# A change to a kernel

A Trainium2 kernel in raw Bass. Each change is traced through the code before it is run; then its result is given, and at the end why.

## The inputs

From the reference program:

~~~python
kernel_name = 'mk_audio_tower_d2_tok_audfeat4096_r4_3700bc'
~~~

The reference program's inputs, by name, type and shape:

~~~text
x: float32 [16, 64, 2048]
L0_tok_conv_in_w: float32 [128, 64, 7]
L0_tok_dw_w: float32 [128, 1, 5]
L0_tok_dw_b: float32 [128]
L0_tok_pw_w: float32 [128, 128, 1]
L0_tok_gn1_w: float32 [128]
L0_tok_gn1_b: float32 [128]
L0_tok_gn2_w: float32 [128]
L0_tok_gn2_b: float32 [128]
L0_attn_Wq: float32 [4096, 1024]
L0_attn_Wk: float32 [1024, 1024]
L0_attn_Wv: float32 [1024, 1024]
L0_attn_Wo: float32 [1024, 4096]
L0_ffn_route_w: float32 [8, 1024]
L0_ffn_A: float32 [8, 16, 1024]
L0_ffn_Bw: float32 [8, 1024, 16]
L1_ffn_W: float32 [1024, 1024]
L1_ffn_b: float32 [1024]
L1_ffn_Wq: float32 [256, 1024]
L1_ffn_Wk: float32 [256, 1024]
L1_ffn_A: float32 [8, 16, 1024]
L1_ffn_Bm: float32 [8, 1024, 16]
~~~

## The kernel

This version passes the check below. Parts that the changes do not touch are left out, as marked.

~~~python
from contextlib import ExitStack
import concourse.bass as bass
from concourse import mybir
F32 = mybir.dt.float32
F32R = mybir.dt.float32r
I32 = mybir.dt.int32
ALU = mybir.AluOpType
ACT = mybir.ActivationFunctionType
AX = mybir.AxisListType
P = 128
NB = 16
C_IN = 64
T_IN = 2048
L = 1024
KT = L // P
BANK = 512
# ... lines 17 to 22 left out
RSQRT_LINKS = 3 + NEWTON * 3
class Links:
    def __init__(self, engine, sem, base):
        self.engine, self.sem, self.base, self.n = engine, sem, base, 0
    def __call__(self, ins):
        self.n += 1
        ins.then_inc(self.sem, 1)
        self.engine.wait_ge(self.sem, self.base + self.n)
def rsqrt(e, y, v, t, link):
    link(e.tensor_scalar(t.bitcast(I32), v.bitcast(I32), 1, None, ALU.logical_shift_right))
    link(e.tensor_scalar(y.bitcast(I32), t.bitcast(I32), -1.0, float(RSQRT_SEED), ALU.mult, ALU.add))
    link(e.tensor_scalar(v, v, -0.5, None, ALU.mult))
    for _ in range(NEWTON):
        link(e.tensor_tensor(t, y, y, ALU.mult))
        link(e.tensor_tensor(t, t, v, ALU.mult))
        link(e.scalar_tensor_tensor(out=y, in0=t, scalar=1.5, in1=y, op0=ALU.add, op1=ALU.mult))
def row(ap3, i):
    return ap3[:, bass.ds(i, 1), :].rearrange("p a n -> p (a n)")
def early(i, n):
    return isinstance(i, int) and i < n
def prime(nc, sems):
    with nc.Block() as block:
        @block.sync
        def _(sp):
            for s in sems:
                sp.sem_inc(s, 1)
def after(engine, sem, count):
    if not early(count, 1):
        engine.wait_ge(sem, count + 1)
def setup_constants(nc, ctx, ident, ones_mean):
    filled = ctx.enter_context(nc.semaphore("const_filled"))
    with nc.Block() as block:
        @block.gpsimd
        def _(pool):
            pool.memset(ident[:, :], 1.0).then_inc(filled, 1)
# ... lines 58 to 62 left out
def conv_stage(nc, h, ident, ones_mean, x, conv_w, dw_w, chan, pw_wT):
# ... lines 64 to 68 left out
    with ExitStack() as ctx:
        def sb(name, shape, dt=F32):
            return ctx.enter_context(nc.sbuf_tensor(name, shape, dt))
        def sem(name):
            return ctx.enter_context(nc.semaphore(name))
# ... lines 74 to 92 left out
        st = [sb(f"cv_st{n}", [P, 4, 6]) for n in range(2)]
        mv = sb("cv_mv", [P, 2, 2])
        mean, dev, var, tmp, rstd, scale, shift = (
# ... lines 96 to 101 left out
        xhi_done, xlo_done = sem("cv_xhi_done"), sem("cv_xlo_done")
# ... lines 103 to 124 left out
        with nc.Block() as block:
            @block.sync
            def _(sp_):
# ... lines 128 to 130 left out
                def body(it, par, on):
                    if not on(0):
                        return
                    if not early(it, 2):
                        sp_.wait_ge(xlo_done, it - 1)
# ... lines 136 to 140 left out
            def _(pool):
# ... lines 142 to 146 left out
                def split_in(i, par):
                    pool.wait_ge(xhi_done, i + 1)
                    if not early(i, 2):
                        pool.wait_ge(conv_done, (i - 1) * NCH)
                    pool.tensor_tensor(x_lo[par][:, :], x_in[par][:, :], x_hi[par][:, :].bitcast(F32),
                                       ALU.subtract).then_inc(xlo_done, 1)
                def body(it, par, on):
# ... lines 154 to 163 left out
                    if on(1):
# ... lines 165 to 168 left out
                        pool.tensor_scalar(tap_0[:, :], gv[:, 0:T2, 0], dww[:, 0:1], ch[:, 0:1],
                                           ALU.mult, ALU.add).then_inc(tap_done, 1)
                steps(pool, body)
            @block.scalar
            def _(act):
# ... lines 174 to 176 left out
                def split_in(i, par):
# ... lines 178 to 180 left out
                    act.copy(x_hi[par][:, :], x_in[par][:, :]).then_inc(xhi_done, 1)
                def body(it, par, on):
# ... lines 183 to 185 left out
                    def evacuate(c):
# ... lines 187 to 189 left out
                        act.copy(raw[par][:, c * BANK:(c + 1) * BANK], cp[:, c, :]).then_inc(raw_done, 1)
# ... lines 191 to 206 left out
                    if on(3):
                        act.activation(row(h, it - 3), pp[:, :, :], ACT.Gelu,
                                       bias=shift[:, 1:2], scale=scale[:, 1:2]).then_inc(gelu2, 1)
                    if on(1):
                        act.activation(g[:, DW_PAD:DW_PAD + T_IN], raw[1 - par][:, :], ACT.Gelu,
                                       bias=shift[:, 0:1], scale=scale[:, 0:1]).then_inc(gelu1, 1)
                steps(act, body)
            @block.vector
            def _(dve):
# ... lines 216 to 237 left out
                def tail(it):
# ... lines 239 to 246 left out
                    dve.tensor_tensor(shift[:, :], gamma_beta[:, :, 1], tmp[:, :], ALU.subtract).then_inc(coef, 1)
# ... lines 248 to 273 left out
            def _(pe):
                pe.wait_ge(w_lo_done, 1)
                def conv(i, par, c):
                    if not early(i, 1):
                        pe.wait_ge(raw_done, (i - 1) * NCH + c + 1)
                    if c == 0:
                        pe.wait_ge(xhi_done, i + 1)
# ... lines 281 to 285 left out
                    if c == 0:
                        pe.wait_ge(xlo_done, i + 1)
                    for q in range(PAIRS):
                        w = slice(q * P, (q + 1) * P)
                        cols = slice(c * BANK + 2 * q, (c + 1) * BANK + 2 * q)
                        last = pe.matmul(cp[:, c, :], cw_hi[:, w], x_lo[par][:, cols], start=False, stop=(q == PAIRS - 1))
                    last.then_inc(conv_done, 1)
                def average(it, on, which):
                    if early(it, 1):
                        return
                    if which == 0:
# ... lines 297 to 300 left out
                        if not early(it, 2):
# ... lines 302 to 304 left out
                    src = mv[:, :, 0] if which == 0 else dev[:, :]
                    pe.matmul(sp[:, 0:2], ones_mean[:, :], src, start=True, stop=True).then_inc(mean_mm, 1)
                def pointwise(i):
                    pe.wait_ge(ylo_done, i + 1)
                    if not early(i, 1):
                        pe.wait_ge(gelu2, i)
                    for c in range(2):
                        cols = slice(c * BANK, (c + 1) * BANK)
# ... lines 313 to 330 left out
HEADS = 4
KV = 8
D = 128
QUARTERS = 4
QB = NB // QUARTERS
# ... lines 336 to 342 stand in the diff
    with ExitStack() as ctx:
        def sb(name, shape, dt=F32):
            return ctx.enter_context(nc.sbuf_tensor(name, shape, dt))
        def sem(name):
            return ctx.enter_context(nc.semaphore(name))
        def psum(name):
            return ctx.enter_context(nc.psum_tensor(name, [P, BANK], F32))
# ... lines 350 to 363 left out
        o_hi = sb("at_ohi", [P, HEADS * P], F32R)
        o_lo = sb("at_olo", [P, HEADS * P], F32R)
        cs = sb("at_cs", [P, 2, P])
        turned = sb("at_turned", [P, QT])
# ... lines 368 to 374 stand in the diff
        total = sb("at_total", [P, HEADS])
        rtotal = sb("at_rtotal", [P, HEADS])
        proj = ctx.enter_context(nc.psum_tensor("at_proj", [P, 2, BANK], F32))
        sc = [psum(f"at_sc{i}") for i in range(2)]
        tp = psum("at_tp")
        ov = psum("at_ov")
        out = ctx.enter_context(nc.psum_tensor("at_out", [P, 2, BANK], F32))
        rope_in = sem("at_rope_in")
        w_staged = [sem(f"at_w_staged{i}") for i in range(2)]
        o_staged = [sem(f"at_o_staged{i}") for i in range(2)]
# ... lines 385 to 390 stand in the diff
        proj_done, roped, vT_done = sem("at_proj_done"), sem("at_roped"), sem("at_vT_done")
        rope_mul = sem("at_rope_mul")
        v_turned, v_done = sem("at_v_turned"), sem("at_v_done")
        sc_done, top_done, ntop_done = sem("at_sc_done"), sem("at_top_done"), sem("at_ntop_done")
        exp_done, rtotal_done, probs_done = sem("at_exp_done"), sem("at_rtotal_done"), sem("at_probs_done")
# ... lines 396 to 402 stand in the diff
        def steps(e, first, step):
            first()
            step(0, -1, 1, False, 2, False)
            def quarter(qt, more):
                with e.Fori(0, KV // 2 - 1) as pair:
                    step(qt, pair * 2, 0, True, 2, False)
# ... lines 409 to 415 stand in the diff
            return qt * KV + g
        def tile_at(s, j):
            return s * TILES + j
        def wrapped(g):
            return g % KV if isinstance(g, int) else g
# ... lines 421 to 435 left out
        def before_turn(g, nxt):
            return isinstance(g, int) and g == KV - 2 and nxt == 2
        assert TILES % 2 == 0 and HEADS % 2 == 0
        with nc.Block() as block:
# ... lines 440 to 442 left out
            def _(sp):
                def load_w(s, g, j):
                    src = w_qkv[bass.ds(wrapped(g), 1), j, :, :].rearrange("a p n -> (a p) n")
                    sp.dma_start(w_stage[j % 2][:, :], src).then_inc(w_staged[j % 2], 16)
                def load_o(s, g, r):
                    src = w_o[bass.ds(wrapped(g), 1), r, :, :].rearrange("a p n -> (a p) n")
                    sp.dma_start(o_stage[r % 2][:, :], src).then_inc(o_staged[r % 2], 16)
                def first():
                    sp.dma_start(cs[:, :, :], rope).then_inc(rope_in, 16)
# ... lines 452 to 455 left out
                    after(sp, wlo_done, 1)
                    load_w(0, 0, 2)
                def step(qt, g, par, att, nxt, turn):
                    s = head_at(qt, g)
                    for what in splits(att, nxt):
                        if what[0] == "w":
                            ahead, j = what[1] + (what[2] + 2) // TILES, (what[2] + 2) % TILES
# ... lines 463 to 465 left out
                        else:
                            r, ahead = (what[1] + 2) % HEADS, (what[1] + 2) // HEADS
# ... lines 468 to 481 left out
            def _(pool):
                def split_w(n, j):
                    after(pool, whi_done, n + 1)
                    pool.tensor_tensor(w_lo[j % 2][:, :], w_stage[j % 2][:, :], w_hi[j % 2][:, :].bitcast(F32),
                                       ALU.subtract).then_inc(wlo_done, 1)
# ... lines 487 to 497 left out
            def _(act):
                def split_w(s, j):
# ... lines 500 to 502 left out
                    act.copy(w_hi[j % 2][:, :], w_stage[j % 2][:, :]).then_inc(whi_done, 1)
                def split_o(s, r):
# ... lines 505 to 507 left out
                    act.copy(wo_hi[:, r, :], o_stage[r % 2][:, :]).then_inc(wohi_done, 1)
                def normalize(qt, b):
                    after(act, norm, (qt + 1) * NORM_LINKS)
                    if b >= 2:
                        after(act, turned_in, qt * UNITS + 2 * b - 2)
                    act.activation(xn[b % 2][:, :], row(h, qt * QB + b), ACT.Identity,
                                   bias=shift[:, b:b + 1], scale=rstd[:, b:b + 1]).then_inc(normed, 1)
                def x_out(qt, b):
                    for c in range(2):
                        after(act, turned_in, qt * UNITS + 2 * b + c + 1)
                        act.copy(x_hi[:, c * KT // 2:(c + 1) * KT // 2, b * P:(b + 1) * P],
                                 proj[:, c, :].rearrange("p (k t) -> p k t", t=P)).then_inc(xhi_done, 1)
# ... lines 520 to 529 left out
                def soft(n, b):
                    after(act, ntop_done, n + 1)
                    after(act, pT_mm, n)
                    for r in range(HEADS):
                        last = act.activation(probs[:, r, :], sc[b % 2][:, r * P:(r + 1) * P], ACT.Exp,
                                              bias=ntop[:, r:r + 1], scale=SCALE, accum_out=total[:, r:r + 1])
# ... lines 536 to 550 left out
                def step(qt, g, par, att, nxt, turn):
# ... lines 552 to 575 left out
                    elif att:
# ... lines 577 to 605 left out
                    if before_turn(g, nxt):
                        normalize(qt + 1, 0)
                        normalize(qt + 1, 1)
                steps(act, first, step)
            @block.vector
            def _(dve):
                def norm_stats(qt, link, b):
                    for c in range(2):
                        link(dve.bn_stats(st[:, b, c, :], row(h, qt * QB + b)[:, c * BANK:(c + 1) * BANK]))
                def norm_coefficients(link):
                    for b in range(QB):
# ... lines 617 to 624 stand in the diff
                    for c in range(2):
                        after(dve, xhi_done, qt * UNITS + 2 * b + c + 1)
                        tiles, cols = slice(c * KT // 2, (c + 1) * KT // 2), slice(b * P, (b + 1) * P)
                        dve.tensor_tensor(x_lo[:, tiles, cols], proj[:, c, :].rearrange("p (k t) -> p k t", t=P),
                                          x_hi[:, tiles, cols].bitcast(F32), ALU.subtract).then_inc(xlo_done, 1)
                def first():
                    link = Links(dve, norm, 1)
# ... lines 632 to 637 stand in the diff
                    n = s * ROPED + (j if j == 0 else j - 1)
                    src = proj[:, j % 2, :]
                    dst = kT[par][:, :] if j == 0 else qT[par][:, j - 2, :]
                    HD = D // 2
                    def cols(ap):
                        return ap.rearrange("p (b t) -> p b t", t=P)
                    def table(which, rows):
                        return cs[rows, which:which + 1, :].to_broadcast([HD if rows != slice(0, P) else P, QB, P])
                    after(dve, proj_done, tile_at(s, j) + 1)
                    after(dve, roped, n)
                    dve.tensor_tensor(cols(dst), cols(src), table(0, slice(0, P)), ALU.mult)\
                       .then_inc(rope_mul, 1)
                    low, high = slice(0, HD), slice(HD, P)
                    dve.tensor_tensor(cols(turned[low, :]), cols(src[high, :]), table(1, high), ALU.mult)\
                       .then_inc(rope_mul, 1)
                    dve.tensor_tensor(cols(turned[high, :]), cols(src[low, :]), table(1, low), ALU.mult)\
                       .then_inc(rope_mul, 1)
                    after(dve, rope_mul, n * 3 + 3)
                    dve.tensor_tensor(dst, dst, turned[:, :], ALU.add).then_inc(roped, 1)
                def top_of(n, b):
# ... lines 658 to 661 left out
                    dve.tensor_scalar(ntop[:, :], top[:, :], -SCALE, None, ALU.mult).then_inc(ntop_done, 1)
                def normalize(n):
                    after(dve, exp_done, n + 1)
                    dve.reciprocal(rtotal[:, :], total[:, :]).then_inc(rtotal_done, 1)
                    after(dve, rtotal_done, n + 1)
                    dve.tensor_tensor(probs[:, :, :], probs[:, :, :],
                                      rtotal[:, :].rearrange("p (r a) -> p r a", a=1).to_broadcast([P, HEADS, P]),
                                      ALU.mult).then_inc(probs_done, 1)
# ... lines 670 to 672 left out
                def add(qt, n, b, nxt):
                    after(dve, out_mm, n + 1)
                    hb = row(h, qt * QB + b)
                    dve.tensor_tensor(hb, hb, out_banks(b, nxt)[:, :, :].rearrange("p a n -> p (a n)"), ALU.add).then_inc(added, 1)
# ... lines 677 to 685 stand in the diff
                        normalize(n)
                        top_of(n + 1, 1)
                        x_low(qt + 1, 1)
                        normalize(n + 1)
                        x_low(qt + 1, 2)
                        x_low(qt + 1, 3)
                    elif att:
                        top_of(n, 0)
                        normalize(n)
                    if nxt:
                        rope_out(s + 1, 1 - par, 0)
                    if att:
                        if not turn:
# ... lines 699 to 701 left out
                            normalize(n + 1)
                        top_of(n + 2, 2)
                        o_split(n)
                        normalize(n + 2)
                    if nxt:
                        rope_out(s + 1, 1 - par, 2)
                    if att:
                        if not nxt:
                            low_o(dve, s, 3, wolo_dve)
                        top_of(n + 3, 3)
                        o_split(n + 1)
# ... lines 713 to 740 stand in the diff
                steps(dve, first, step)
            @block.tensor
            def _(pe):
                def turn_rows(qt, *batches):
                    for b in batches:
                        after(pe, normed, qt * QB + b + 1)
                        for c in range(2):
                            if b > 0:
                                after(pe, xlo_done, qt * UNITS + 2 * b + c - 1)
                            for k in range(KT // 2):
                                at = (c * KT // 2 + k) * P
                                last = pe.transpose(proj[:, c, k * P:(k + 1) * P], xn[b % 2][:, at:at + P],
                                                    ident[:, :])
                            last.then_inc(turned_in, 1)
                def project(qt, s, g, j):
                    after(pe, wlo_done, tile_at(s, j) + 1)
                    if j == 0:
                        after(pe, xlo_done, (qt + 1) * UNITS)
# ... lines 759 to 763 left out
                    for k in range(KT):
                        w = slice(k * P, (k + 1) * P)
# ... lines 766 to 769 left out
                def scores(s, n, par, b):
                    if b == 0:
                        after(pe, roped, (s + 1) * ROPED)
                    cols = slice(b * P, (b + 1) * P)
# ... lines 774 to 777 left out
                def turn_probs(s, n, b):
# ... lines 779 to 783 left out
                    for r in range(HEADS):
                        last = pe.transpose(tp[:, r * P:(r + 1) * P], probs[:, r, :], ident[:, :])
# ... lines 786 to 845 left out
GROUP = 4
class Rows:
    LINKS = 3 + RSQRT_LINKS + 1
    def __init__(self, nc, ctx, name, h, ident):
        def sb(n, shape, dt=F32):
            return ctx.enter_context(nc.sbuf_tensor(f"{name}_{n}", shape, dt))
        def sem(n):
            return ctx.enter_context(nc.semaphore(f"{name}_{n}"))
        self.h, self.ident = h, ident
        self.xn = sb("xn", [P, L])
        self.x_hi = [sb(f"xhi{i}", [P, KT, P], F32R) for i in range(2)]
        self.x_lo = [sb(f"xlo{i}", [P, KT, P], F32R) for i in range(2)]
        self.st = sb("st", [P, GROUP, 2, 6])
        self.mv = sb("mv", [P, GROUP, 2])
        self.var, self.tmp, self.root = (sb(n, [P, GROUP]) for n in ("var", "tmp", "root"))
        self.rstd, self.shift = sb("rstd", [P, GROUP]), sb("shift", [P, GROUP])
        self.dummy = sb("dummy", [P, 1])
        self.tp = ctx.enter_context(nc.psum_tensor(f"{name}_tp", [P, 2, BANK], F32))
        self.norm = sem("norm")
        self.normed = sem("normed")
        self.turned = sem("turned")
        self.hi_done = sem("xhi_done")
        self.lo_done = sem("xlo_done")
        self.sems = [self.norm, self.normed, self.turned, self.hi_done, self.lo_done]
    def stats(self, dve, group, tiles):
        for i in tiles:
            hb = row(self.h, group * GROUP + i)
            for c in range(2):
                last = dve.bn_stats(self.st[:, i, c, :], hb[:, c * BANK:(c + 1) * BANK])
        if GROUP - 1 in tiles:
            self.coefficients(dve, group, last)
    def coefficients(self, dve, group, last):
        link = Links(dve, self.norm, group * self.LINKS + 1)
        link(last)
        dve.memset(self.dummy[:, :], 0.0)
        for i in range(GROUP):
            last = dve.bn_aggr(self.mv[:, i, :], self.st[:, i, :, :])
        link(last)
        link(dve.tensor_scalar(self.var[:, :], self.mv[:, :, 1], EPS, None, ALU.add))
        rsqrt(dve, self.root[:, :], self.var[:, :], self.tmp[:, :], link)
        after(dve, self.normed, group * GROUP)
        dve.tensor_copy(self.rstd[:, :], self.root[:, :])
        link(dve.scalar_tensor_tensor(out=self.shift[:, :], in0=self.mv[:, :, 0], scalar=-1.0,
                                      in1=self.root[:, :], op0=ALU.mult, op1=ALU.mult))
        assert link.n == self.LINKS
    def normalize(self, act, group, i):
        t = group * GROUP + i
        after(act, self.norm, (group + 1) * self.LINKS)
        after(act, self.turned, t)
        act.activation(self.xn[:, :], row(self.h, t), ACT.Identity,
                       bias=self.shift[:, i:i + 1], scale=self.rstd[:, i:i + 1]).then_inc(self.normed, 1)
    def turn(self, pe, t):
        after(pe, self.normed, t + 1)
        after(pe, self.lo_done, t)
        for k in range(KT):
            last = pe.transpose(self.tp[:, k // 4, (k % 4) * P:(k % 4 + 1) * P],
                                self.xn[:, k * P:(k + 1) * P], self.ident[:, :])
        last.then_inc(self.turned, 1)
    def high(self, act, t, par, used, count):
        after(act, self.turned, t + 1)
# ... lines 906 to 912 left out
def tile_steps(e, before, body, finish):
    GROUPS = NB // GROUP
    def group(g, first, last):
        for i in range(GROUP):
            body(g, i, g * GROUP + i, lambda k: not (first and i + k < 0 or last and i + k >= GROUP))
    before()
    group(0, True, False)
    with e.Fori(1, GROUPS - 1) as g:
        group(g, False, False)
    group(GROUPS - 1, False, True)
    finish()
def landing(nc, ctx, name, shape):
# ... lines 925 to 930 stand in the diff
        self.name, self.src, self.n = name, src, src.shape[1]
        self.chunks = -(-self.n // self.CHUNK)
        self.raw, self.lo = landing(nc, ctx, f"{name}_lo", [P, self.n])
        self.landed = [ctx.enter_context(nc.semaphore(f"{name}_landed{c}")) for c in range(self.chunks)]
    def add_high(self, nc, ctx):
        self.hi = ctx.enter_context(nc.sbuf_tensor(f"{self.name}_hi", [P, self.n], F32R))
        self.hi_done = ctx.enter_context(nc.semaphore(f"{self.name}_hi_done"))
        self.lo_done = ctx.enter_context(nc.semaphore(f"{self.name}_lo_done"))
        return self
    def cols(self, c):
        return slice(c * self.CHUNK, min(self.n, (c + 1) * self.CHUNK))
# ... lines 942 to 960 left out
class ScreenTables:
    def __init__(self, nc, ctx, f_dram, c_dram):
        f_raw, self.f_hi = landing(nc, ctx, "sc_fhi", [P, KT // 2, L])
        c_raw, self.c_hi = landing(nc, ctx, "sc_chi", [P, KT // 2, HALF])
        self.landed = ctx.enter_context(nc.semaphore("sc_tables_landed"))
        self.rounded = ctx.enter_context(nc.semaphore("sc_tables_rounded"))
        def pair(ap, k):
            return ap[:, k:k + 2, :].rearrange("p k n -> p (k n)")
        self.chunks = [(self.f_hi[:, k, :], f_raw[:, k, :], f_dram[:, k * L:(k + 1) * L])
                       for k in range(KT // 2)]
        self.chunks += [(pair(self.c_hi, k), pair(c_raw, k), c_dram[:, k * HALF:(k + 2) * HALF])
                        for k in range(0, KT // 2, 2)]
    def load(self, sp):
        for _, raw, src in self.chunks:
            sp.dma_start(raw, src).then_inc(self.landed, 16)
    def round(self, pool):
# ... lines 977 to 983 stand in the diff
        def sem(name):
# ... lines 985 to 991 stand in the diff
        atf = sb("mx_atf", [P, 1])
        weight = sb("mx_weight", [P, EXPERTS])
        numbers = sb("mx_numbers", [P, EXPERTS])
        wh = sb("mx_wh", [P, ER])
        wt_hi = sb("mx_wthi", [P, P], F32R)
        wt_lo = sb("mx_wtlo", [P, P], F32R)
        pj = ctx.enter_context(nc.psum_tensor("mx_pj", [P, BANK], F32))
        wt = ctx.enter_context(nc.psum_tensor("mx_wt", [P, BANK], F32))
        out = ctx.enter_context(nc.psum_tensor("mx_out", [P, 2, BANK], F32))
        numbers_in, pj_done, route = sem("mx_numbers_in"), sem("mx_pj_done"), sem("mx_route")
        wh_done, wt_mm, wthi_done, wtlo_done = sem("mx_wh_done"), sem("mx_wt_mm"), sem("mx_wthi"), sem("mx_wtlo")
        out_mm, added = sem("mx_out_mm"), sem("mx_added")
        prime(nc, rows.sems + [pj_done, route, wh_done, wt_mm, wthi_done, wtlo_done, out_mm, added])
        ROUTE_LINKS = 5
        with nc.Block() as block:
            @block.sync
            def _(sp):
                ar.load(sp)
                sp.dma_start(numbers[:, :], experts).then_inc(numbers_in, 16)
                b.load(sp)
                tables.load(sp)
            @block.gpsimd
            def _(pool):
                tables.round(pool)
            @block.scalar
            def _(act):
                def before():
                    ar.high(act)
                    rows.normalize(act, 0, 0)
                    rows.high(act, 0, 0, pj_done, 0)
                    rows.normalize(act, 0, 1)
                    b.high(act)
                def body(g, i, t, on):
# ... lines 1025 to 1027 left out
                    after(act, out_mm, t)
                    act.copy(wt_hi[:, :], wt[:, 0:P]).then_inc(wthi_done, 1)
                    if on(2):
                        rows.normalize(act, g + (i + 2) // GROUP, (i + 2) % GROUP)
                tile_steps(act, before, body, lambda: None)
# ... lines 1033 to 1039 stand in the diff
                    dve.wait_ge(numbers_in, 16)
                def route_of(t):
                    after(dve, pj_done, t + 1)
                    link = Links(dve, route, t * ROUTE_LINKS + 1)
# ... lines 1044 to 1049 left out
                    link(dve.tensor_scalar(weight[:, :], numbers[:, :], atf[:, :], best[:, 0:1],
                                           ALU.is_equal, ALU.mult))
                    assert link.n == ROUTE_LINKS
                    after(dve, wt_mm, t)
                    dve.tensor_tensor(wh[:, :].rearrange("p (e r) -> p e r", r=RANK),
                                      pj[:, 0:ER].rearrange("p (e r) -> p e r", r=RANK),
                                      weight[:, :].rearrange("p (e a) -> p e a", a=1).to_broadcast([P, EXPERTS, RANK]),
                                      ALU.mult).then_inc(wh_done, 1)
                def add(t):
                    after(dve, out_mm, t + 1)
                    hb = row(h, t)
                    dve.tensor_tensor(hb, hb, out[:, :, :].rearrange("p a n -> p (a n)"), ALU.add).then_inc(added, 1)
                def body(g, i, t, on):
                    route_of(t)
                    if on(1):
                        rows.low(dve, t + 1, (i + 1) % 2)
                    if on(-1):
                        add(t - 1)
# ... lines 1068 to 1075 stand in the diff
                def before():
                    rows.turn(pe, 0)
                    ar.ready(pe)
                    b.ready(pe)
                def outputs(t):
                    after(pe, wtlo_done, t + 1)
                    after(pe, added, t)
                    for c in range(2):
                        w = slice(c * BANK, (c + 1) * BANK)
# ... lines 1085 to 1088 left out
                def body(g, i, t, on):
# ... lines 1090 to 1092 left out
                    for k in range(KT):
                        w = slice(k * ROUTED, (k + 1) * ROUTED)
# ... lines 1095 to 1104 left out
                    pe.transpose(wt[:, 0:P], wh[:, :], ident[:, :]).then_inc(wt_mm, 1)
                tile_steps(pe, before, body, lambda: outputs(NB - 1))
# ... lines 1107 to 1109 left out
def screen(nc, h, ident, tables, rstd, shift, flag, weights):
    with ExitStack() as ctx:
        def sb(name, shape, dt=F32):
            return ctx.enter_context(nc.sbuf_tensor(name, shape, dt))
        def sem(name):
            return ctx.enter_context(nc.semaphore(name))
        f_hi, c_hi = tables.f_hi, tables.c_hi
        xn = [sb(f"sc_xn{i}", [P, L]) for i in range(2)]
        folded = [sb(f"sc_folded{i}", [P, 2, BANK]) for i in range(2)]
        x_hi = [sb(f"sc_xhi{i}", [P, KT, QT], F32R) for i in range(2)]
        squares = [sb(f"sc_sq{i}", [P, 2, BANK]) for i in range(2)]
        power = [sb(f"sc_pw{i}", [P, KT // 2, QT], F32R) for i in range(2)]
        st = sb("sc_st", [P, QB, 2, 6])
        mv = sb("sc_mv", [P, NB, 2])
        var, tmp = sb("sc_var", [P, QB]), sb("sc_tmp", [P, QB])
# ... lines 1125 to 1131 left out
        norm, normed, turned, hi_done = sem("sc_norm"), sem("sc_normed"), sem("sc_turned"), sem("sc_hi_done")
# ... lines 1133 to 1135 left out
        NORM_LINKS = 3 + RSQRT_LINKS + 1
        FT = KT // 2
        with nc.Block() as block:
# ... lines 1139 to 1143 left out
            def _(dve):
                def stats(qt, b):
                    for c in range(2):
                        last = dve.bn_stats(st[:, b, c, :], h[:, qt * QB + b, c * BANK:(c + 1) * BANK])
                    if b < QB - 1:
                        return
                    link = Links(dve, norm, qt * NORM_LINKS)
                    these = slice(qt * QB, (qt + 1) * QB)
                    link(last)
                    for b in range(QB):
                        last = dve.bn_aggr(mv[:, qt * QB + b, :], st[:, b, :, :])
                    link(last)
                    link(dve.tensor_scalar(var[:, :], mv[:, these, 1], EPS, None, ALU.add))
                    rsqrt(dve, rstd[:, these], var[:, :], tmp[:, :], link)
                    link(dve.scalar_tensor_tensor(out=shift[:, these], in0=mv[:, these, 0], scalar=-1.0,
                                                  in1=rstd[:, these], op0=ALU.mult, op1=ALU.mult))
                    assert link.n == NORM_LINKS
                def fold(qt, b):
                    t = qt * QB + b
                    dve.wait_ge(normed, t + 1)
                    if t >= 2:
                        dve.wait_ge(turned, t - 1)
# ... lines 1166 to 1186 left out
                dve.wait_ge(topped, NB)
# ... lines 1188 to 1196 left out
            def _(act):
                def rows(qt, b):
                    t = qt * QB + b
                    act.wait_ge(norm, (qt + 1) * NORM_LINKS)
                    if t >= 2:
                        act.wait_ge(fold_done, t - 1)
                    act.activation(xn[t % 2][:, :], h[:, t, :], ACT.Identity,
                                   bias=shift[:, t:t + 1], scale=rstd[:, t:t + 1]).then_inc(normed, 1)
                def high(qt, b):
                    t = qt * QB + b
                    act.wait_ge(turned, t + 1)
# ... lines 1208 to 1236 left out
            def _(pe):
                def turn(qt, b):
# ... lines 1239 to 1245 left out
                    last.then_inc(turned, 1)
# ... lines 1247 to 1271 left out
                pe.wait_ge(tables.rounded, len(tables.chunks))
# ... lines 1273 to 1281 left out
                pe.transpose(tp[0:1, 0, 0:P], least[:, :], ident[:, :]).then_inc(least_t, 1)
# ... lines 1283 to 1287 left out
def delay_average(nc, ctx, h, ident, f_dram, g_dram, lags, rstd, shift):
    def sb(name, shape, dt=F32):
        return ctx.enter_context(nc.sbuf_tensor(name, shape, dt))
    fwd, inv = sb("da_fwd", [P, KT, L]), sb("da_inv", [P, KT, L])
    lag_row = sb("da_lags", [P, L])
    xn, corr, spread, one = (sb(f"da_{n}", [P, L]) for n in ("xn", "corr", "spread", "one"))
# ... lines 1294 to 1301 left out
    tables = ctx.enter_context(nc.semaphore("da_tables"))
# ... lines 1303 to 1310 left out
    def sync(sp):
        sp.dma_start(fwd[:, :, :].rearrange("p k n -> p (k n)"), f_dram).then_inc(tables, 16)
        sp.dma_start(inv[:, :, :].rearrange("p k n -> p (k n)"), g_dram).then_inc(tables, 16)
        sp.dma_start(lag_row[:, :], lags).then_inc(tables, 16)
    def scalar(act):
        act.wait_ge(cleared, 1)
        with act.Fori(0, NB) as t:
            turn(act, t, "xn", lambda: act.activation(
                xn[:, :], row(h, t), ACT.Identity,
                bias=shift[:, bass.ds(t, 1)], scale=rstd[:, bass.ds(t, 1)]))
# ... lines 1321 to 1329 left out
    def vector(dve):
        dve.wait_ge(tables, 48)
# ... lines 1332 to 1367 left out
            turn(dve, t, "added", lambda: dve.tensor_tensor(
                row(h, t), row(h, t), mm[:, :, :].rearrange("p a n -> p (a n)"), ALU.add))
    def tensor(pe):
        pe.wait_ge(tables, 48)
        def turned(t, name, src, tiles):
# ... lines 1373 to 1393 left out
def delay_stage(nc, h, ident, f_dram, g_dram, lags, rstd, shift, flag):
    with ExitStack() as ctx:
        def sb(name, shape, dt=F32):
            return ctx.enter_context(nc.sbuf_tensor(name, shape, dt))
# ... lines 1398 to 1401 left out
        with nc.Block() as block:
# ... lines 1403 to 1413 left out
            def _(dve):
                with dve.If(only_zero(dve) < 1):
                    vector(dve)
                with dve.Else():
                    dve.tensor_scalar(gain[:, :], rstd[:, :], 1.0, None, ALU.add).then_inc(gained, 1)
# ... lines 1419 to 1423 left out
            def _(act):
                with act.If(only_zero(act) < 1):
                    scalar(act)
                with act.Else():
                    act.wait_ge(gained, 1)
                    for t in range(ACT_TILES):
                        act.activation(h[:, t, :], h[:, t, :], ACT.Identity,
                                       bias=shift[:, t:t + 1], scale=gain[:, t:t + 1])
# ... lines 1432 to 1434 left out
def final_stage(nc, h, ident, w_t, qka, bm, bias, out_dram):
    SC = float(DK) ** -0.5
    with ExitStack() as ctx:
        def sb(name, shape, dt=F32):
            return ctx.enter_context(nc.sbuf_tensor(name, shape, dt))
        def sem(name):
            return ctx.enter_context(nc.semaphore(name))
# ... lines 1442 to 1444 left out
        rows = Rows(nc, ctx, "fn", h, ident)
# ... lines 1446 to 1458 left out
        out_mm, added = sem("fn_out_mm"), sem("fn_added")
        stored = sem("fn_stored")
        prime(nc, rows.sems + [ka_done, q_done, gate, exp_done, biased, wh_done, wt_mm, wthi_done, wtlo_done, out_mm, added])
        GATE_LINKS = 6
        with nc.Block() as block:
            @block.sync
            def _(sp):
                w.load(sp)
                sp.dma_start(bias_row[:, :], bias).then_inc(bias_in, 16)
# ... lines 1468 to 1471 left out
                sp.wait_ge(stored, 16 * NB)
            @block.gpsimd
            def _(pool):
# ... lines 1475 to 1477 left out
                with pool.Fori(0, NB) as t:
                    after(pool, rows.normed, t + 1)
                    pool.tensor_tensor(row(h, t), row(h, t), bias_row[:, :], ALU.add).then_inc(biased, 1)
# ... lines 1481 to 1504 left out
            def _(dve):
# ... lines 1506 to 1510 left out
                def gate_of(t):
# ... lines 1512 to 1523 left out
                    dve.tensor_tensor(wh[:, :].rearrange("p (e r) -> p e r", r=RANK),
                                      ka[:, QK:QK + ER].rearrange("p (e r) -> p e r", r=RANK),
                                      w8[:, :].rearrange("p (e a) -> p e a", a=1).to_broadcast([P, EXPERTS, RANK]),
                                      ALU.mult).then_inc(wh_done, 1)
                def add(t, par):
# ... lines 1529 to 1531 left out
                    dve.tensor_tensor(hb, hb, out[:, par, :, :].rearrange("p a n -> p (a n)"), ALU.add)\
                       .then_inc(added, 1)
# ... lines 1534 to 1545 left out
            def _(pe):
                def group(par, dst, weight, width, lo, hi, final=True):
                    xh, xl = rows.x_hi[par], rows.x_lo[par]
                    for k in range(KT):
                        cols = slice(k * width + lo, k * width + hi)
                        pe.matmul(dst, xh[:, k, :], weight.hi[:, cols], start=(k == 0), stop=False)
                        pe.matmul(dst, xh[:, k, :], weight.lo[:, cols], start=False, stop=False)
                        mm = pe.matmul(dst, xl[:, k, :], weight.hi[:, cols], start=False,
                                       stop=(final and k == KT - 1))
                    return mm
                def body(g, i, t, on):
                    par = i % 2
                    after(pe, rows.lo_done, t + 1)
                    if early(t, 1):
                        qka.ready(pe)
                    after(pe, wtlo_done, t)
                    group(par, qp[:, 0:QK], qka, QKA, 0, QK).then_inc(q_done, 1)
                    after(pe, wh_done, t)
                    group(par, ka[:, 0:QK + ER], qka, QKA, QK, QKA).then_inc(ka_done, 1)
                    if on(1):
                        rows.turn(pe, t + 1)
                    if early(t, 1):
                        w.ready(pe)
                        bm.ready(pe)
                    else:
                        after(pe, added, t - 1)
                    group(par, out[:, par, 0, :], w, L, 0, BANK, final=False)
                    after(pe, wh_done, t + 1)
                    pe.transpose(qp[:, 0:P], wh[:, :], ident[:, :]).then_inc(wt_mm, 1)
                    group(par, out[:, par, 1, :], w, L, BANK, L, final=False)
                    after(pe, wtlo_done, t + 1)
                    for c in range(2):
                        cols = slice(c * BANK, (c + 1) * BANK)
# ... lines 1579 to 1584 left out
def audio_tower(nc, x, conv_w, dw_w, chan, pw_t, w_qkv, w_o, rope, a_route, bw, experts, dft_fwd, dft_inv,
                lag_cos, lags, w_t, qka_t, bm_t, bias, out):
    with ExitStack() as ctx:
        h = ctx.enter_context(nc.sbuf_tensor("h", [P, NB, L], F32))
        ident = ctx.enter_context(nc.sbuf_tensor("ident", [P, P], F32))
# ... lines 1590 to 1608 stand in the diff
def _layout(a):
    import numpy as np
    def flat(m):
        return np.ascontiguousarray(m)
# ... lines 1613 to 1621 left out
    q = head_tiles(a["L0_attn_Wq"]).reshape(KV, HEADS, P, L)
# ... lines 1623 to 1636 left out
    return {
# ... lines 1638 to 1642 left out
        "w_qkv": flat(np.concatenate([k, v, q], 1)),
        "w_o": flat(a["L0_attn_Wo"].T.reshape(KV, HEADS, D, L)),
        "rope": flat(np.stack([np.cos(angle), turn], 1).astype(np.float32)),
        "a_route": moving(np.concatenate([a["L0_ffn_A"].reshape(ER, L), a["L0_ffn_route_w"]], 0)),
        "bw": flat(a["L0_ffn_Bw"].transpose(0, 2, 1).reshape(ER, L)),
        "experts": all_rows(np.arange(EXPERTS, dtype=np.float32)),
        "dft_fwd": packed(fwd),
        "dft_inv": packed(inv),
        "lag_cos": packed(inv[:HALF, 1:HALF + 1][np.r_[0:HALF:2, 1:HALF:2]]),
        "lags": all_rows(np.arange(L, dtype=np.float32)),
# ... lines 1653 to 1671 left out
~~~

## The check

Each version is built for the chip and then run in the instruction-level simulator with its race detector on. The run must end, and the outputs must be finite and agree with the reference within bounds. A version can fail by a data race, a semaphore race, a deadlock, NaN or inf, wrong values, a read of memory that it has not written, or a refusal by the build. The simulator fills memory that was never written with NaN and refuses most reads of bytes that still belong to an earlier tile.

## Change 1, to the kernel above

~~~diff
--- before.py
+++ after.py
@@ -336,7 +336,7 @@
 QT = QB * P
 TILES = 2 + HEADS
 SCALE = float(D) ** -0.5
-def attention_stage(nc, h, ident, w_qkv, w_o, rope):
+def attention_stage(nc, h, ident, w_qkv, w_o, rope, next_rstd, next_shift):
     STEPS = QUARTERS * KV
     ROPED = TILES - 1
     UNITS = 2 * QB
@@ -368,7 +368,7 @@
         xn = [sb(f"at_xn{i}", [P, L]) for i in range(2)]
         st = sb("at_st", [P, QB, 2, 6])
         mv = sb("at_mv", [P, QB, 2])
-        var, rstd, tmp, shift = (sb(f"at_{n}", [P, QB]) for n in ("var", "rstd", "tmp", "shift"))
+        var, rstd, tmp, shift, root = (sb(f"at_{n}", [P, QB]) for n in ("var", "rstd", "tmp", "shift", "root"))
         dummy = sb("at_dummy", [P, 1])
         top = sb("at_top", [P, HEADS])
         ntop = sb("at_ntop", [P, HEADS])
@@ -385,6 +385,7 @@
         whi_done, wlo_done = sem("at_whi_done"), sem("at_wlo_done")
         wohi_done, wolo_done = sem("at_wohi_done"), sem("at_wolo_done")
         wolo_dve = sem("at_wolo_dve")
+        ahead = sem("at_ahead")
         norm = sem("at_norm")
         normed, turned_in = sem("at_normed"), sem("at_turned_in")
         xhi_done, xlo_done = sem("at_xhi_done"), sem("at_xlo_done")
@@ -396,7 +397,7 @@
         pT_mm, pT_done, ov_mm = sem("at_pT_mm"), sem("at_pT_done"), sem("at_ov_mm")
         ohi_done, olo_done = sem("at_ohi_done"), sem("at_olo_done")
         out_mm, added = sem("at_out_mm"), sem("at_added")
-        prime(nc, [whi_done, wlo_done, wohi_done, wolo_done, norm, normed, turned_in, xhi_done, xlo_done,
+        prime(nc, [whi_done, wlo_done, wohi_done, wolo_done, ahead, norm, normed, turned_in, xhi_done, xlo_done,
                    proj_done, roped, vT_done, rope_mul, v_turned, v_done, sc_done, top_done, ntop_done, exp_done,
                    rtotal_done, probs_done, pT_mm, pT_done, ov_mm, ohi_done, olo_done, out_mm, added])
         NORM_LINKS = 3 * QB + 1 + RSQRT_LINKS + 1
@@ -409,7 +410,8 @@
                     step(qt, pair * 2 + 1, 1, True, 2, False)
                 step(qt, KV - 2, 0, True, 2 if more else 1, False)
                 step(qt, KV - 1, 1, True, 2 if more else 0, more)
-            with e.Fori(0, QUARTERS - 1) as qt:
+            quarter(0, True)
+            with e.Fori(1, QUARTERS - 1) as qt:
                 quarter(qt, True)
             quarter(QUARTERS - 1, False)
         def head_at(qt, g):
@@ -617,8 +619,10 @@
                         dve.memset(dummy[:, :], 0.0)
                         link(dve.bn_aggr(mv[:, b, :], st[:, b, :, :]))
                     link(dve.tensor_scalar(var[:, :], mv[:, :, 1], EPS, None, ALU.add))
-                    rsqrt(dve, rstd[:, :], var[:, :], tmp[:, :], link)
-                    link(dve.scalar_tensor_tensor(out=shift[:, :], in0=mv[:, :, 0], scalar=-1.0, in1=rstd[:, :],
+                    rsqrt(dve, root[:, :], var[:, :], tmp[:, :], link)
+                def keep_coefficients(link, rstd, shift):
+                    dve.tensor_scalar(rstd, root[:, :], 1.0, None, ALU.mult)
+                    link(dve.scalar_tensor_tensor(out=shift, in0=mv[:, :, 0], scalar=-1.0, in1=root[:, :],
                                                   op0=ALU.mult, op1=ALU.mult))
                     assert link.n == NORM_LINKS
                 def x_low(qt, b):
@@ -632,6 +636,7 @@
                     for b in range(QB):
                         norm_stats(0, link, b)
                     norm_coefficients(link)
+                    keep_coefficients(link, rstd[:, :], shift[:, :])
                     for b in range(QB):
                         x_low(0, b)
                 def rope_out(s, par, j):
@@ -677,9 +682,14 @@
                 def step(qt, g, par, att, nxt, turn):
                     s = head_at(qt, g)
                     n = s * QB
-                    stats = before_turn(g, nxt)
-                    if stats:
-                        link = Links(dve, norm, (qt + 1) * NORM_LINKS + 1)
+                    turn_next = before_turn(g, nxt)
+                    for_next_stage = isinstance(g, int) and g == KV - 1 and not early(qt, 1)
+                    if turn_next:
+                        stats_of, link = qt + 1, Links(dve, norm, (qt + 1) * NORM_LINKS + 1)
+                    elif for_next_stage:
+                        stats_of, link = qt - 1, Links(dve, ahead, (qt - 1) * NORM_LINKS + 1)
+                        after(dve, added, qt * (KV * QB))
+                    stats = turn_next or for_next_stage
                     if turn:
                         top_of(n, 0)
                         x_low(qt + 1, 0)
@@ -713,28 +723,33 @@
                         add(qt, n, 0, nxt)
                         normalize(n + 3)
                     if stats:
-                        norm_stats(qt + 1, link, 0)
+                        norm_stats(stats_of, link, 0)
                     if nxt:
                         rope_out(s + 1, 1 - par, 3)
                     if stats:
-                        norm_stats(qt + 1, link, 1)
+                        norm_stats(stats_of, link, 1)
                     if att:
                         o_split(n + 2)
                         add(qt, n + 1, 1, nxt)
                     if stats:
-                        norm_stats(qt + 1, link, 2)
+                        norm_stats(stats_of, link, 2)
                     if nxt:
                         rope_out(s + 1, 1 - par, 4)
                     if stats:
-                        norm_stats(qt + 1, link, 3)
+                        norm_stats(stats_of, link, 3)
                     if att:
                         o_split(n + 3)
                         add(qt, n + 2, 2, nxt)
                     if nxt:
                         rope_out(s + 1, 1 - par, 5)
                     if stats:
+                        norm_coefficients(link)
+                    if turn_next:
                         after(dve, normed, (qt + 1) * QB)
-                        norm_coefficients(link)
+                        keep_coefficients(link, rstd[:, :], shift[:, :])
+                    elif for_next_stage:
+                        these = bass.ds(stats_of * QB, QB)
+                        keep_coefficients(link, next_rstd[:, these], next_shift[:, these])
                     if att:
                         add(qt, n + 3, 3, nxt)
                 dve.wait_ge(rope_in, 16)
@@ -925,6 +940,25 @@
     with nc.sbuf_tensor(f"{name}_raw", shape, F32) as raw:
         pass
     return raw, ctx.enter_context(nc.sbuf_tensor(name, shape, F32R))
+class RowsAhead(Rows):
+    def __init__(self, nc, ctx, name, h, ident, rstd, shift):
+        super().__init__(nc, ctx, name, h, ident)
+        self.all_rstd, self.all_shift = rstd, shift
+        last = slice(NB - GROUP, NB)
+        self.rstd, self.shift = rstd[:, last], shift[:, last]
+    def last_stats(self, dve, tiles):
+        for i in tiles:
+            for c in range(2):
+                last = dve.bn_stats(self.st[:, i, c, :], self.h[:, NB - GROUP + i, c * BANK:(c + 1) * BANK])
+        if GROUP - 1 in tiles:
+            self.coefficients(dve, 0, last)
+    def normalize(self, act, group, i):
+        t = group * GROUP + i
+        if not early(group, NB // GROUP - 1):
+            after(act, self.norm, self.LINKS)
+        after(act, self.turned, t)
+        act.activation(self.xn[:, :], row(self.h, t), ACT.Identity, bias=self.all_shift[:, bass.ds(t, 1)],
+                       scale=self.all_rstd[:, bass.ds(t, 1)]).then_inc(self.normed, 1)
 class Weight:
     CHUNK = 1024
     def __init__(self, nc, ctx, name, src):
@@ -977,7 +1011,7 @@
         pool.wait_ge(self.landed, 16 * len(self.chunks))
         for hi, raw, _ in self.chunks:
             pool.tensor_copy(hi, raw).then_inc(self.rounded, 1)
-def mixture_stage(nc, h, ident, a_route, bw, experts, tables):
+def mixture_stage(nc, h, ident, a_route, bw, experts, tables, rstd, shift):
     with ExitStack() as ctx:
         def sb(name, shape, dt=F32):
             return ctx.enter_context(nc.sbuf_tensor(name, shape, dt))
@@ -985,7 +1019,7 @@
             return ctx.enter_context(nc.semaphore(name))
         ar = Weight(nc, ctx, "mx_ar", a_route).add_high(nc, ctx)
         b = Weight(nc, ctx, "mx_b", bw).add_high(nc, ctx)
-        rows = Rows(nc, ctx, "mx", h, ident)
+        rows = RowsAhead(nc, ctx, "mx", h, ident, rstd, shift)
         logits = sb("mx_logits", [P, EXPERTS])
         best = sb("mx_best", [P, 8])
         at = sb("mx_at", [P, 8], mybir.dt.uint32)
@@ -1033,7 +1067,6 @@
             @block.vector
             def _(dve):
                 def before():
-                    rows.stats(dve, 0, range(GROUP))
                     ar.low(dve)
                     rows.low(dve, 0, 0)
                     b.low(dve)
@@ -1068,8 +1101,8 @@
                     after(dve, wthi_done, t + 1)
                     dve.tensor_tensor(wt_lo[:, :], wt[:, 0:P], wt_hi[:, :].bitcast(F32), ALU.subtract)\
                        .then_inc(wtlo_done, 1)
-                    if i < 2 and on(GROUP):
-                        rows.stats(dve, g + 1, (2 * i, 2 * i + 1))
+                    if early(g, 1):
+                        rows.last_stats(dve, (i,))
                 tile_steps(dve, before, body, lambda: add(NB - 1))
             @block.tensor
             def _(pe):
@@ -1590,19 +1623,19 @@
         ones_mean = ctx.enter_context(nc.sbuf_tensor("ones_mean", [P, P], F32))
         setup_constants(nc, ctx, ident, ones_mean)
         conv_stage(nc, h, ident, ones_mean, x, conv_w, dw_w, chan, pw_t)
-        attention_stage(nc, h, ident, w_qkv, w_o, rope)
-        middle_stages(nc, h, ident, (a_route, bw, experts), (dft_fwd, dft_inv, lag_cos, lags),
+        rstd, shift = (ctx.enter_context(nc.sbuf_tensor(n, [P, NB], F32)) for n in ("rstd", "shift"))
+        attention_stage(nc, h, ident, w_qkv, w_o, rope, rstd, shift)
+        middle_stages(nc, h, ident, rstd, shift, (a_route, bw, experts), (dft_fwd, dft_inv, lag_cos, lags),
                       (w_t, qka_t, bm_t, bias), out)
-def middle_stages(nc, h, ident, mixture, delay, final, out):
+def middle_stages(nc, h, ident, rstd, shift, mixture, delay, final, out):
     dft_fwd, dft_inv, lag_cos, lags = delay
     w_t, qka_t, bm_t, bias = final
     with ExitStack() as ctx:
-        rstd, shift = (ctx.enter_context(nc.sbuf_tensor(f"dl_{n}", [P, NB], F32)) for n in ("rstd", "shift"))
         flag = ctx.enter_context(nc.sbuf_tensor("dl_flag", [1, 1], I32))
         qka, bm = Weight(nc, ctx, "fn_qka", qka_t), Weight(nc, ctx, "fn_bm", bm_t)
         with ExitStack() as inner:
             tables = ScreenTables(nc, inner, dft_fwd, lag_cos)
-            mixture_stage(nc, h, ident, *mixture, tables)
+            mixture_stage(nc, h, ident, *mixture, tables, rstd, shift)
             screen(nc, h, ident, tables, rstd, shift, flag, (qka, bm))
         delay_stage(nc, h, ident, dft_fwd, dft_inv, lags, rstd, shift, flag)
         final_stage(nc, h, ident, w_t, qka, bm, bias, out)
~~~

### Trace

1. The hunks, in order:
 - `attention_stage` takes `next_rstd, next_shift`.
 - `at_root` [128,4] is added, and so is semaphore `ahead`, which is also put in `prime`.
 - `steps` peels `quarter(0, True)` and loops over `Fori(1, QUARTERS - 1)`.
 - `norm_coefficients` now ends at `root`. `keep_coefficients` writes the scale and the shift.
 - `first` calls `keep_coefficients`.
 - The vector `step` gains `for_next_stage`, with `stats_of`, a Links on `ahead` and a wait on `added`. The wait on `normed` moves behind `norm_coefficients`.
 - `RowsAhead` is added, and the mixture uses it. `rows.stats` leaves `before`, and `last_stats` runs for g = 0.
 - `rstd`/`shift` [128,16] move to the outer scope, before attention.

2. Link counts. `norm_stats` makes 2 links per batch, 8 in all. `norm_coefficients` makes 4 for `bn_aggr`, 1 for the epsilon add and RSQRT_LINKS. `keep_coefficients` makes 1. The sum 8 + 4 + 1 + RSQRT_LINKS + 1 equals `3 * QB + 1 + RSQRT_LINKS + 1`, so the moved assert holds.

3. Peeled loop. The trips were qt = 0,1,2 then 3; now they are 0, then 1,2, then 3. With qt = 0 as an integer, `after(..., 0)` omits its wait. `prime` has put the semaphore at 1, and that wait would ask for 1, so omitting it changes nothing. Other uses, such as `(qt + 1) * NORM_LINKS` and `row(h, qt*QB + b)`, accept an integer. `before_turn` looks at g and nxt only, so turns still fall at quarters 0, 1, 2. Loads one ahead at g = 7 go through `wrapped(8)`, which gives 0, and those two ahead go through `wrapped(9)`, which gives 1. Some bodies of `splits` are left out.

4. Which steps take the new statistics? `g == KV - 1 and not early(qt, 1)`: qt = 0 is early and skipped. The register qt in the loop is not early, giving 1 and 2, and integer 3 follows. `stats_of` is 0, 1, 2, with bases 1, NORM_LINKS + 1 and 2*NORM_LINKS + 1 on `ahead`. The primed 1 plus each full round of NORM_LINKS matches these. The opening `step(0, -1, ...)` has g = -1 and is neither kind. KV-2 and KV-1 differ, so the two kinds never share a step.

5. Are the rows of quarter qt-1 final when `bn_stats` reads them? Each quarter makes KV*QB = 32 adds, each raising `added`. At qt = 1, `after(dve, added, 32)` waits for 33: the prime and all 32 adds of quarter 0. At qt = 3 it waits for 97. The adds are issued by this same queue in earlier steps, their last one closing step KV-1 of the earlier quarter, so the wait cannot hold back its own producer. Later adds touch rows of quarter qt only. The read is ordered.

6. Does `ahead` work overwrite something that the scalar engine still reads? At g = 7 with turn, `normalize(qt + 1, b)` may still read `at_rstd` and `at_shift`. The new pass writes `st`, `mv`, `var`, `tmp`, `root` and columns of `next_rstd`/`next_shift`. The printed scalar code reads only the first pair, so no byte is shared. The turn pass at KV-2 ended with a linked wait, and the new pass serialises on its own links.

7. The moved `normed` wait. In front of it now run the writes of `mv`, `var`, `tmp` and `root`, used by the vector engine alone. The writes of `rstd` and `shift`, the bytes ACT reads, come in `keep_coefficients` behind `after(dve, normed, (qt + 1) * QB)`. The old protection still stands where it is needed.

8. In `keep_coefficients`, `tensor_scalar(rstd, root, 1.0, None, mult)` has no semaphore. Its input `root` was waited for by the last rsqrt link. The next instruction, `scalar_tensor_tensor`, reads `mv` and `root` and not `rstd`, so there is no read of fresh data. Its increment serves readers on ACT. The Trainium skill's PSUM page states that the VectorE queue is strict FIFO, and its VectorE page says the next op does not start until the pipe drains. The exceptions there are ops that are not held; both ops here start at partition 0, and the later op finishing implies the copy before it. `Rows.coefficients` has the same shape with `tensor_copy`. Operands are [128,4] fp32 in SBUF on both sides; the dynamic `bass.ds(stats_of * QB, QB)` gives 0, 4, 8, inside 16 columns.

9. Who writes `rstd` columns before the mixture reads them? Attention writes 0..3, 4..7, 8..11, all with waited links before the block ends. Columns 12..15 come from `last_stats` in the mixture. ACT in `before` reads columns 0 and 1, written in the preceding block, so losing `rows.stats` there takes no needed wait away.

10. `last_stats`. At g = 0, i = 0..3, vector takes `bn_stats` of h tiles 12..15. In group 0 the adds go to tiles 0..2, so these rows hold the attention result. At i = 3, `coefficients(dve, 0, last)` starts at base 1 with LINKS = 3 + RSQRT_LINKS + 1: last, aggregate, epsilon, rsqrt, shift. The assert matches. `after(dve, self.normed, 0)` is skipped; the columns written, 12..15, are unread so far. `self.rstd[:, :]` slices an access pattern, as `row(...)[:, ...]` does.

11. ACT waits. Integer groups 0 and 1 need no wait and read columns 0..5 during group 0. In the loop `group` is a register, so `after(act, self.norm, self.LINKS)` waits for LINKS + 1, exactly the final value. The first such wait is at t = 4, ahead of normalizing tile 6. Could vector be stuck before t = 3's `last_stats`? That needs `wthi_done` 4, issued by ACT in body 3, and `rows.low` of tile 4, whose row was normalized in body 2. Both precede the ACT wait, so no cycle. Columns 12..15 are read at groups equal to 3, after that wait.

12. Later stages. `screen` rewrites all of `rstd` and `shift` in its own block, after the mixture block, so its writes follow the ACT reads. Tensor names `rstd` and `shift` carry no clash in the printed code. Growth in attention is 128 + 16 bytes per partition before padding; the full total cannot be formed from the printed lines. Local `ahead` in sp's `step` shadows only there.

13. Forecast: every checked order closes. The riskiest new access is the mixture's read of `all_rstd` columns 12..15, closed by `after(act, self.norm, self.LINKS)`, with `after(dve, added, qt * (KV * QB))` next. What remains is the unseen space total and unseen step helpers. A pass is expected.

Verdict before the run: it passes the check (chance of passing: 87 in 100).

### Result

The version passed the check.

## Why change 1 passed

A near version deadlocked:

~~~text
DeadlockException: Deadlock detected!
simulate(): machine quiescent with 17 timeline(s) still parked — deadlock:
  core 0 I-11429: parked on SemWait { wait: SyncWait { sync_type: semaphore, id: 173, ant_name: Some("mx_norm"), wait_mode: sem_ge_imm, wait_value: Some(17), wait_reg: None }, receive_overhead_ns: 4 }
  core 0 I-11673: parked on SemWait { wait: SyncWait { sync_type: semaphore, id: 176, ant_name: Some("mx_xhi_done"), wait_mode: sem_ge_imm, wait_value: Some(6), wait_reg: None }, receive_overhead_ns: 7 }
[cut]
~~~

From that version to this one:

~~~diff
--- before.py
+++ after.py
@@ -955,5 +955,5 @@
     def normalize(self, act, group, i):
         t = group * GROUP + i
-        if not early(group, 1):
+        if not early(group, NB // GROUP - 1):
             after(act, self.norm, self.LINKS)
         after(act, self.turned, t)
~~~

The most fragile place is the scalar engine's wait in `RowsAhead.normalize`. It must come before any read of columns 12..15, yet after everything the vector engine needs to finish `last_stats`.

The last `last_stats` call runs in vector body 3. Before that call the body runs `route_of(t)`, `rows.low(dve, t + 1, (i + 1) % 2)` for tile 4, and later `after(dve, wthi_done, t + 1)`. So it needs tile 4 normalized, which scalar body 2 does through `rows.normalize(act, g + (i + 2) // GROUP, (i + 2) % GROUP)` with group 1, and it needs scalar body 3.

The near version used `early(group, 1)`, so group 1 waited there. The message shows `mx_norm` parked at 17, which is `LINKS` + 1, with `LINKS` 16. The park on `mx_xhi_done` at 6 is likely the vector engine in `rows.low` for tile 4; the message does not name the engine. Each side waits for the other.

`early(group, NB // GROUP - 1)` exempts the integer groups 0 and 1. Their columns come from attention. The first wait then falls at t = 4, before tile 6, when scalar body 3 has been issued. Group 3 still waits before columns 12..15. The deciding rule comes from the code: a wait must not stand ahead, on its own in-order queue, of work its producer needs. The printed parks fit it, and the one line that differs removes the fault.

The trace in hindsight. The forecast was right. Step 11 decided it: it placed the first scalar wait at t = 4 and checked that tile 4's normalization and scalar body 3 precede it, which is exactly the cycle that the near version closes. Step 11 leaned on left-out lines of the mixture's scalar body and of `Rows.high`.

Step 8's claim that the later op's finish implies the earlier copy is an inference. The Trainium skill's VectorE page says a next op that is not held starts earlier, and two ops at partition 0 are not held by start quadrant. The pass accepts the pair in the simulator and settles nothing about a chip.

The result settles the open space total and the unseen step helpers of steps 12 and 13 for the check.

To carry over. When statistics move into a later stage's own loop, find the first body in which the consumer's wait is really issued, integer and register groups separately, and check that nothing the producer still needs lies behind that wait on the consumer's queue.
